# A change to a kernel

A Trainium2 kernel in raw Bass. Each change is traced through the code before it is run; then its result is given, and at the end why.

## The inputs

The reference program's inputs, by name, type and shape:

~~~text
x: float32 [16, 128, 1024]
ctx_4096: float32 [16, 128, 1024]
g_xattn: float32 [1]
g_ffn: float32 [1]
L0_xattn_weight: float32 [128, 128, 3]
L0_ffn_gate_w: float32 [1024, 8]
L0_ffn_up_w: float32 [1024, 2048]
L0_ffn_down_w: float32 [2048, 1024]
L0_ffn_fc1_w: float32 [1024, 512]
L0_ffn_fc2_w: float32 [512, 1024]
L0_ffn_expert_w: float32 [512, 512]
L0_ffn_ln_gamma: float32 [1024]
L0_ffn_ln_beta: float32 [1024]
~~~

## The kernel

This version passes the check below. Parts that the changes do not touch are left out, as marked.

~~~python
from contextlib import ExitStack
import concourse.bass as bass
from concourse import mybir
ALU = mybir.AluOpType
ACT = mybir.ActivationFunctionType
AX = mybir.AxisListType
F32 = mybir.dt.float32
# ... lines 8 to 15 stand in the diff
LOG_ACT = 10
LOG_W = 14
LAT_SHIFT = -15
HID_SHIFT = -45
WX, WG, WF1, WUP, W2E, WDN = range(6)
LO, HI = 0, 1
def flamingo_block(nc, x, ctx, g_xattn, g_ffn, w_xattn, w_gate, w_up, w_down, w_fc1, w_fc2,
                   w_expert, ln_gamma, ln_beta, out):
    B, C, T = x.shape
    INT = w_up.shape[1]
    LAT = w_fc1.shape[1]
    NE = w_gate.shape[1]
    KB = T // P
    IT = INT // P
    LT = LAT // P
    BB = 4
# ... lines 32 to 39 left out
    with ExitStack() as es:
        def sb(name, shape, dt):
            return es.enter_context(nc.sbuf_tensor(name, shape, dt))
# ... lines 43 to 54 left out
        fc1_raw = big[:, (KB - 2) * INT:].rearrange("p (k l) -> p k l", k=KB)
# ... lines 56 to 78 left out
        fc1_junk = home[:, 0:2, :].bitcast(BF16).rearrange("p b (k l) -> p (b k) l", l=LAT)
# ... lines 80 to 83 left out
        scr_a = sb("scr", [P, T], F32)
        sides_a = sb("sides", [P, T + 2], F32)
        side_a = sb("sim_side", [P, T + 2], F32)
        squares = [y[:, :].bitcast(BF16), sides_a[:, 0:T].bitcast(BF16)]
        hbuf = side_a[:, 0:1024].rearrange("p (b t) -> p b t", b=2)
        def as_pairs(buf):
            return buf.bitcast(F16).rearrange("p (s t) -> p s t", s=2)
        spare = [hid[:, 2 * T + (T + 2) * k:2 * T + (T + 2) * (k + 1)] for k in range(5)]
        scr = [scr_a[:, :], spare[3][:, 0:T]]
        fp = [as_pairs(b) for b in (sides_a[:, :], spare[2], spare[0], spare[1])]
        fp_flat = [b.bitcast(F16) for b in (sides_a[:, :], spare[2], spare[0], spare[1])]
        U = [ring_f[:, 0:G, :].bitcast(F16).rearrange("p g (s t) -> p g s t", s=2),
             lgb[:, 0:G * T].bitcast(F16).rearrange("p (g s t) -> p g s t", g=G, s=2)]
        sim_side = [side_a[:, :], spare[4]]
        sim_self = [ring_f[:, 3, :], bet]
        x_buf = [work[:, 0, :], work[:, 1, :], x_tail[:, 0, :], x_tail[:, 1, :]]
        prod_first = [w2_raw[:, 2, :], w2_raw[:, 3, :]]
# ... lines 101 to 106 stand in the diff
            .rearrange("p (s t) -> p s t", s=5)
        sums_0, nrm_0, nt_0 = first_row[:, 0:2, :], first_row[:, 2, :], first_row[:, 3:5, :]
        part = sb("part", [P, 2, BB * CH + 1], F32)
        sums = sb("sums", [P, 72], F32)
        nrm = sb("nrm", [P, 36], F32)
        nt = sb("nt", [P, 2, 36], F32)
        simo = sb("simo", [P, 2, 32], F32)
        g_col = sb("g_col", [P, 2], F32)
        th = sb("th", [P, 2], F32)
        amx = sb("amx", [P, 8], F32)
        fro = sb("fro", [P, LT + IT], F32)
        amr = sb("amr", [P, 8], F32)
        wexp = sb("wexp", [P, 8], I32)
        wsc = sb("wsc", [P, 8], F32)
# ... lines 121 to 124 left out
        mv = sb("mv", [P, 3, 2], F32)
        sd = sb("sd", [P, 3, 4], F32)
        rs = sb("rs", [P, 3, 2], F32)
        LX, L1, LY = range(3)
        st_x = sb("st_x", [P, BB, 2, 6], F32)
        mv_x = sb("mv_x", [P, BB, 2], F32)
        sd_x = sb("sd_x", [P, 4, BB], F32)
        rs_x = sb("rs_x", [P, 2, BB], F32)
        lg = sb("lg", [P, BB, NE], F32)
        top = sb("top", [P, BB, 8], F32)
        rw = sb("rw", [P, BB], F32)
        zeros = sb("zeros", [P, 2], F32)
        psS = ps("psS", [P, T])
        psR = ps("psR", [P, T])
# ... lines 139 to 144 stand in the diff
        small_in = sem("small_in")
        g_in = sem("g_in")
        e_in, f2_in, f1_in, gb_in = sem("e_in"), sem("f2_in"), sem("f1_in"), sem("gb_in")
        upraw_in = [sem(f"upraw_in{k}") for k in range(KB)]
        dnraw_in = [sem(f"dnraw_in{k}") for k in range(IT)]
        x_in = [sem(f"x_in{k}") for k in range(2)]
        x_tail_in = [sem(f"x_tail_in{k}") for k in range(2)]
        ctx_in = sem("ctx_in")
        ctx_first_in = [sem(f"ctx_first_in{k}") for k in range(BB)]
        u_in = [sem(f"u_in{k}") for k in range(2)]
        shift_out = sem("shift_out")
        sim_in = [sem(f"sim_in{k}") for k in range(2)]
        fc1_out = [sem(f"fc1_out{k}") for k in range(LT)]
        ring_in = [sem(f"ring_in{k}") for k in range(NR)]
# ... lines 159 to 162 left out
        amax_rdy, amax_all = sem("amax_rdy"), sem("amax_all")
# ... lines 164 to 184 left out
        f_hi, f_rdy = sem("f_hi"), sem("f_rdy")
        p_done, comb, left_sum = sem("p_done"), sem("comb"), sem("left_sum")
# ... lines 187 to 206 left out
        SCALE_T = 12
# ... lines 208 to 221 left out
        def _(sp):
            def ahead(value):
                return value if isinstance(value, int) else sp.snap(sp.to_reg(value))
            def load_x(m, j, slot):
                sp.dma_start(work[:, slot, :], x[bass.ds(BB * m + j, 1)].rearrange("o p t -> p (o t)"))\
                    .then_inc(x_in[slot], 16)
            def load_ctx(m, j):
# ... lines 229 to 231 left out
                sp.dma_start(scr[0], ctx[bass.ds(q, 1)].rearrange("o p t -> p (o t)"))\
                    .then_inc(ctx_in, 16)
            def store_sims(m):
                sp.wait_ge(simo_rdy, m + 1)
                first = BB * T * m
                sp.dma_start(side_dram[bass.ds(first + 2, BB * T)].rearrange("(c t) -> c t", t=32), simo[:, 0, :])\
                    .then_inc(simrow_out, 16)
                sp.dma_start(self_dram[bass.ds(first, BB * T)].rearrange("(c t) -> c t", t=32), simo[:, 1, :])\
# ... lines 240 to 252 left out
            def sims_into(q, b):
                side = side_dram[bass.ds(q * T + 1, T + 1)].rearrange("(a t) -> a t", a=1)
                same = self_dram[bass.ds(q * T, T)].rearrange("(a t) -> a t", a=1)
                sp.dma_start(sim_side[b][:, 0:T + 1], side.broadcast_to([P, T + 1])).then_inc(sim_in[b], 16)
                sp.dma_start(sim_self[b], same.broadcast_to([P, T])).then_inc(sim_in[b], 16)
            def phase_a_loads(m, j):
# ... lines 259 to 262 left out
                sp.wait_ge(f_rdy, f_count)
# ... lines 264 to 280 left out
            def first_unfold(j):
                sp.wait_ge(f_rdy, j + 1)
# ... lines 283 to 302 left out
            def up_half(n, phase_a, first=False):
                m = n + 1
                for t in range(UT):
                    if t == 0:
                        sp.wait_ge(p_done, 2 * BB * m)
                    if t == G:
                        sp.wait_ge(rs_rdy[L1], BB * m)
                    if t >= NR:
                        sp.wait_ge(up_done, UT * n + t - NR + 1)
                    if first and t < LT:
                        sp.wait_ge(fc1_out[t], 16)
                    elif first:
                        sp.wait_ge(stg_out[t % NR], 16 * ((t - LT) // NR + 1))
                    sp.dma_start(ring_f[:, t % NR, :].bitcast(F16), pair_dram[t])\
                        .then_inc(ring_in[t % NR], 16)
                    if phase_a:
                        if t == NR - 1:
                            sp.wait_ge(tr_done, 2 * BB * m)
                            load_ctx(m, 0)
                            sp.wait_ge(home_rdy, BB * m - 1)
                            load_x(m, 0, 0)
                            if not first:
                                sp.wait_ge(home_rdy, BB * m)
                                load_x(m, 1, 1)
                        for j in range(1, BB):
                            if t == sim_tile(first, j) + (2 if first else 3):
                                load_ctx(m, j)
                if phase_a:
                    store_sims(m)
                    if first:
                        sp.wait_ge(dn_sq, IT)
                        load_x(m, 1, 1)
# ... lines 335 to 352 left out
            sp.dma_start(fc1_raw, w_fc1.rearrange("(k p) l -> p k l", p=P)).then_inc(f1_in, 16)
# ... lines 354 to 366 left out
            up_half(0, True, first=True)
# ... lines 368 to 376 left out
            with sp.Fori(1, NB - 1) as n:
                up_half(n, True)
                for j in range(BB):
                    phase_a_loads(n + 1, j)
            up_half(NB - 1, False)
            sp.wait_ge(out_done, 16 * (B + 1))
        @block.gpsimd
        def _(pool):
# ... lines 385 to 395 left out
            def pad(b):
                for c0, c1 in ((0, 1), (T + 1, T + 3), (2 * T + 3, 2 * T + 4)):
                    pool.tensor_tensor(fp_flat[b][:, c0:c1], zeros[:, 0:c1 - c0], zeros[:, 0:c1 - c0], ALU.add)
# ... lines 399 to 402 left out
            def finish(n, j):
# ... lines 404 to 406 left out
                pool.tensor_tensor(y[:, :], y[:, :], home[:, j, :], ALU.add)
                pool.drain().then_inc(y_fin, 1)
            def keep(m, j):
                pool.wait_ge(rs_rdy[L1], BB * m + j + 1)
                pool.wait_ge(xn_rdy, BB * m + j + 1)
                pool.tensor_tensor(home[:, j, :], work[:, j % 2, :], bet, ALU.add).then_inc(home_rdy, 1)
            def dn_lo(c):
                pool.wait_ge(dn_hi, c + 1)
                pool.tensor_scalar(dn_raw(c), dn_raw(c), wsc[:, WDN:WDN + 1], 1.0, ALU.mult, ALU.mult)
                pool.drain()
                pool.tensor_tensor(dn[:, c, LO, :], dn_raw(c), dn[:, c, HI, :], ALU.subtract)\
                    .then_inc(dn_rdy[1], 1)
            def move_w2():
                for l in range(LT):
                    pool.wait_ge(w2_lo, l + 1)
                    pool.tensor_scalar(w2[:, l, HI, :], hi_tmp[:, l % 2, :], 1.0, 1.0, ALU.mult,
                                       ALU.mult).then_inc(w2_rdy, 1)
# ... lines 424 to 429 stand in the diff
            for b in range(2):
                pool.memset(prod_first[b][:, T - 1:T], 0.0)
            pool.drain()
            pool.memset(pick[:, NR0 - 1:NR0], 1.0)
            pool.affine_select(out=ident[:, :], in_=ident[:, :], compare_op=ALU.not_equal, fill=1.0,
                               base=0, pattern=[[-1, P]], channel_multiplier=1)
            for k in range(4):
                pool.affine_select(out=fold[:, :], in_=fold[:, :], compare_op=ALU.not_equal, fill=1.0,
                                   base=-32 * k, pattern=[[-1, 32]], channel_multiplier=1)
                pool.drain()
            for b in range(BB):
                pad(b)
            pool.drain().then_inc(pads_rdy, 1)
            pool.drain().then_inc(const_rdy, 1)
            for j in range(BB):
                pool.wait_ge(ctx_first_in[j], 16)
                if j >= 2:
                    pool.wait_ge(prod_used, 2 * (j - 2) + 1)
                c = ctx_first[:, j, :]
                pool.tensor_tensor(prod_first[j % 2][:, 0:T - 1], c[:, 0:T - 1], c[:, 1:T], ALU.mult)\
                    .then_inc(prod1, 1)
            for j in range(BB):
# ... lines 452 to 463 stand in the diff
                pool.wait_ge(xn_rdy, j + 1)
                pool.tensor_scalar(home[:, j, :], x_buf[j], 1.0, 1.0, ALU.mult, ALU.mult)\
                    .then_inc(home_rdy, 1)
            for j in range(BB):
                for h in range(2):
                    pool.wait_ge(comb, 2 * j + h + 1)
                    left, same = scr[j % 2][:, 0:HALF], sim_self[j % 2][:, HALF * h:HALF * h + HALF]
                    pool.tensor_tensor(left, left, same, ALU.add).then_inc(left_sum, 1)
# ... lines 472 to 485 stand in the diff
                if first:
                    for c in range(1, 4, 2):
                        dn_lo(c)
                pads(n + 1)
                if first:
                    for c in range(5, IT, 2):
                        dn_lo(c)
                    pool.wait_ge(gb_in, 32)
                    pool.tensor_scalar(gam, gam, th[:, 1:2], 1.0, ALU.mult, ALU.mult)
                    pool.tensor_scalar(bet, bet, th[:, 1:2], 1.0, ALU.mult, ALU.mult)
                    pool.drain()
                    for k in range(BB):
                        pool.tensor_tensor(home[:, k, :], home[:, k, :], bet, ALU.add)
            def down_half(n, phase_a):
                for j in range(BB if phase_a else BB - 1):
                    finish(n, j)
                    if phase_a:
                        keep(n + 1, j)
            up_half(0, first=True)
            down_half(0, True)
            with pool.Fori(1, NB - 1) as n:
                up_half(n)
# ... lines 508 to 510 left out
        def _(act):
# ... lines 512 to 517 left out
            def f_pairs(m, j):
# ... lines 519 to 522 left out
                if first:
                    act.wait_ge(pads_rdy, 1)
                    if j >= 2:
                        act.wait_ge(f_rdy, j - 1)
# ... lines 527 to 542 left out
            def xt_his(m, j, h):
                bank = first_turn_bank(j, h) if isinstance(m, int) and m == 0 else psP[:, h, :]
# ... lines 545 to 547 left out
            def finish(n, j):
# ... lines 549 to 554 left out
                act.dma_start(out[bass.ds(q, 1)].rearrange("o p t -> p (o t)"), y[:, :])\
                    .then_inc(out_done, 16)
            def take_s(n, j, phase_a):
# ... lines 558 to 561 left out
            def up_half(n, phase_a, first=False):
                m = n + 1
                for t in range(UT):
                    if first and t < NR:
                        for it in range(NR * t, NR * t + NR):
                            tile_hi(it)
                            if it > 0:
                                tile_out(it - 1)
                        if t == NR - 1:
                            tile_out(IT - 1)
                    if first and t == LT + 8:
                        for k in range(NR):
                            act.wait_ge(stg_out[k], 16 * (IT // NR))
                    act.wait_ge(up_done, UT * n + t + 1)
                    bank = up_bank[t % NR]
                    if t < LT:
                        act.activation(lat[:, t, 0, :], bank, ACT.Copy, scale=2.0 ** LAT_SHIFT)\
                            .then_inc(l_hi, 1)
                    else:
                        i = IT * n + t - LT
                        buf = hbuf[:, t % 2, :]
                        if t >= LT + 2:
                            act.wait_ge(h_rdy, i - 1)
                        act.activation(buf, bank, ACT.Relu, scale=2.0 ** HID_SHIFT).then_inc(relu_rdy, 1)
                        act.wait_ge(sq_hid, i + 1)
                        act.activation(hT[:, t - LT, 0, :], buf, ACT.Copy).then_inc(h_hi, 1)
                    if phase_a and t == SUMS_T + 1:
                        norms(m)
                    if phase_a and t == LNX_T:
                        std(LX, BB * m)
                    if first:
                        for c in range(*DN_LOAD.get(t, (0, 0))):
                            act.dma_start(dn_raw(c), w_down[P * c:P * c + P, :]).then_inc(dnraw_in[c], 16)
                        for l in range(*W2_SPLIT.get(t, (0, 0))):
                            w2_split_hi(l)
                        for c in range(*DN_SQUARE.get(t, (0, 0))):
                            if c == 0:
                                act.wait_ge(w2_rdy, LT)
                            act.wait_ge(dnraw_in[c], 16)
                            act.activation(hi_tmp[:, 0, :].bitcast(BF16), dn_raw(c), ACT.Square,
                                           accum_out=fro[:, LT + c:LT + c + 1])
                            act.drain().then_inc(dn_sq, 1)
                        for c in range(*DN_SPLIT.get(t, (0, 0))):
                            dn_split_hi(c)
            def w2_split_hi(l):
# ... lines 607 to 609 left out
                act.activation(hi_tmp[:, l % 2, :], w2_raw[:, l, :], ACT.Copy, scale=wsc[:, W2E:W2E + 1])\
                    .then_inc(w2_hi, 1)
            def dn_split_hi(c):
# ... lines 613 to 615 left out
                act.activation(dn[:, c, HI, :], dn_raw(c), ACT.Copy, scale=wsc[:, WDN:WDN + 1])\
# ... lines 617 to 627 left out
            def down_half(n, phase_a, first=False):
                m = n + 1
                for j in range(BB):
                    if phase_a:
# ... lines 632 to 637 left out
                    if phase_a:
# ... lines 639 to 642 left out
                    take_s(n, j, phase_a)
                    if phase_a:
                        for h in range(2):
                            xt_his(m, j, h)
                if phase_a:
# ... lines 648 to 659 left out
            def up_squares(k):
# ... lines 661 to 666 left out
                act.activation(squares[n % 2], up_raw[:, k, :], ACT.Square).then_inc(sq_rdy, 1)
# ... lines 668 to 673 left out
            def w2_squares(l):
                act.drain()
                act.activation(squares[0][:, 0:T], w2_raw[:, l, :], ACT.Square, accum_out=fro[:, l:l + 1])
# ... lines 677 to 679 left out
            def ctx_squares(j):
                act.wait_ge(prod1, j + 1)
                act.activation(ctx_first[:, j, :], ctx_first[:, j, :], ACT.Square).then_inc(prod0, 1)
# ... lines 683 to 685 left out
            ctx_squares(1)
            f_pairs(0, 0)
            ctx_squares(2)
            ctx_squares(3)
            for j in range(1, BB):
                f_pairs(0, j)
            act.wait_ge(s0_rdy, 1)
            act.activation(nrm_0[:, 0:P + 1], sums_0[:, 0, 0:P + 1], ACT.Sqrt).then_inc(nrm_rdy, 1)
            for k in range(LT):
                act.wait_ge(eT_done, k + 1)
                act.activation(ET[:, k, :], up_bank[k], ACT.Copy).then_inc(eT_rdy, 1)
            act.wait_ge(scale_rdy, 1)
            act.wait_ge(wxT_done, 1)
            act.activation(wx[:, :, 0, :], psM[:, 0:G * P].rearrange("p (g o) -> p g o", g=G), ACT.Copy,
# ... lines 700 to 706 stand in the diff
            for t in range(LT):
                act.activation(fc1_staging[:, t, 0], fc1_raw[:, :, P * t:P * t + P], ACT.Copy,
                               scale=wsc[:, WF1:WF1 + 1]).then_inc(fc1_hi, 1)
            for t in range(LT):
                act.wait_ge(fc1_rdy, t + 1)
                act.dma_start(pair_dram[t], fc1_staging[:, t].rearrange("p s k i -> p (s k i)"))\
                    .then_inc(fc1_out[t], 16)
            w2_evac(1)
            for j in range(BB):
                for k in UP_SQ[j]:
                    up_squares(k)
                std(L1, j)
                x1_normal(0, j)
                if j == 0:
# ... lines 721 to 735 left out
            up_half(0, True, first=True)
            down_half(0, True, first=True)
            with act.Fori(1, NB - 1) as n:
                up_half(n, True)
                down_half(n, True)
            up_half(NB - 1, False)
            down_half(NB - 1, False)
        @block.vector
        def _(dve):
            def half_stats(k, src, h):
                dve.bn_stats(st[:, k, h, :], src[:, HALF * h:HALF * h + HALF])
            def stats(k, src, mvk, sdk, halves=(0, 1)):
# ... lines 748 to 752 left out
                dve.tensor_scalar(sdk[:, 0:1], mvk[:, 1:2], LN_EPS, None, ALU.add).then_inc(var_rdy[k], 1)
            def scale_bias(k, q, scale, mvk, sdk, rsk):
# ... lines 755 to 759 left out
                dve.tensor_scalar(sdk[:, 3:4], sdk[:, 3:4], -0.5, 1.5, ALU.mult, ALU.add)
# ... lines 761 to 770 left out
            def sum_products(m, j, which):
# ... lines 772 to 783 left out
                dve.tensor_reduce(part[:, which, CH * j:CH * j + CH],
                                  y[:, :].rearrange("p (c a) -> p c a", a=32), AX.X, ALU.add)
# ... lines 786 to 789 left out
            def cosines(m):
                dve.wait_ge(sums_done, m + 1)
                dve.tensor_copy(sums[:, 0:65], psM[:, 0:65])
# ... lines 793 to 801 left out
                dve.tensor_tensor(a, a, c, ALU.add)
# ... lines 803 to 815 left out
            def first_cosines():
                dve.wait_ge(sums_done, 1)
                for s in range(2):
                    dve.tensor_copy(sums_0[:, s, 0:P], psP[0:NR0, s, 0:P])
# ... lines 820 to 822 left out
                dve.tensor_copy(sums_0[:, 0, P:P + 1], psP[0:NR0, 2, 0:1])
# ... lines 824 to 832 left out
                dve.tensor_tensor(n, n, nt_0[:, 1, 0:P + 1], ALU.add)
# ... lines 834 to 842 left out
                dve.drain().then_inc(simo_rdy, 1)
            def f_los(m, j):
                dve.wait_ge(f_hi, BB * m + j + 1)
                dve.tensor_tensor(fp[0][:, 1, 1:T + 1], scr[0], fp[0][:, 0, 1:T + 1], ALU.subtract)\
                    .then_inc(f_rdy, 1)
            def fc1_los():
                for t in range(LT):
                    dve.wait_ge(fc1_hi, t + 1)
                    dve.scalar_tensor_tensor(out=fc1_staging[:, t, 1], in0=fc1_raw[:, :, P * t:P * t + P],
                                             scalar=wsc[:, WF1:WF1 + 1], in1=fc1_staging[:, t, 0],
                                             op0=ALU.mult, op1=ALU.subtract).then_inc(fc1_rdy, 1)
            def combine(m, j):
                first = isinstance(m, int) and m == 0
                q = BB * m + j
                xr = x_buf[j] if first else work[:, j % 2, :]
                b = j % 2 if first else 0
                if first:
                    dve.wait_ge(sim_in[b], 32 * (j // 2 + 1))
                else:
                    dve.wait_ge(sim_in[0], 32 * (q - 1))
                for h in range(2):
                    t0 = HALF * h
                    dve.wait_ge(p_done, 2 * q + h + 1)
                    xh = xr[:, t0:t0 + HALF]
                    left, right = scr[b][:, 0:HALF], scr[b][:, HALF:T]
                    same = sim_self[b][:, t0:t0 + HALF]
                    dve.scalar_tensor_tensor(out=left, in0=psP[:, 0, :], scalar=c_x,
                                             in1=sim_side[b][:, t0:t0 + HALF], op0=ALU.mult, op1=ALU.mult)
                    dve.scalar_tensor_tensor(out=same, in0=psP[:, 1, :], scalar=c_x, in1=same,
                                             op0=ALU.mult, op1=ALU.mult)
                    dve.scalar_tensor_tensor(out=right, in0=psP[:, 2, :], scalar=c_x,
                                             in1=sim_side[b][:, t0 + 1:t0 + HALF + 1], op0=ALU.mult,
                                             op1=ALU.mult)
                    dve.drain().then_inc(comb, 1)
                    if not first:
                        dve.tensor_tensor(left, left, same, ALU.add)
                    dve.tensor_tensor(xh, xh, right, ALU.add)
# ... lines 880 to 884 left out
                    dve.tensor_tensor(xh, xh, left, ALU.add)
# ... lines 886 to 893 left out
            def x_stats_first():
# ... lines 895 to 903 left out
                dve.tensor_scalar(v, mv_x[:, :, 1], LN_EPS, None, ALU.add)
# ... lines 905 to 912 left out
                dve.tensor_scalar(c, c, -0.5, 1.5, ALU.mult, ALU.add)
# ... lines 914 to 920 left out
            def xt_los(m, j, halves=(0, 1)):
                for h in halves:
                    bank = first_turn_bank(j, h) if isinstance(m, int) and m == 0 else psP[:, h, :]
# ... lines 924 to 927 left out
            def pow2(lo, hi, src, mult, add):
                dve.tensor_scalar(src, src, 2.0 ** -80, None, ALU.max)
                dve.drain()
                dve.tensor_scalar(wexp[:, lo:hi], src.bitcast(I32), mult, add, ALU.mult, ALU.add)
                dve.drain()
                dve.tensor_scalar(wsc[:, lo:hi].bitcast(I32), wexp[:, lo:hi], -2.0 ** 23,
                                  (254 + LOG_W) * 2.0 ** 23, ALU.mult, ALU.add)
                dve.tensor_scalar(wp[:, lo:hi].bitcast(I32), wexp[:, lo:hi], 2.0 ** 23, None, ALU.mult)
                dve.drain()
            def take_r(n, j):
# ... lines 938 to 940 left out
                dve.scalar_tensor_tensor(out=y[:, :], in0=psR[:, :], scalar=rw[:, j:j + 1], in1=y[:, :],
                                         op0=ALU.mult, op1=ALU.add).then_inc(r_evac, 1)
# ... lines 943 to 945 left out
            def routing(n):
                dve.wait_ge(gate_done, n + 1)
                lgp = psM[:, 128:128 + BB * 2 * NE].rearrange("p (j s e) -> p j s e", j=BB, s=2)
                dve.tensor_copy(lg[:, :, :], lgp[:, :, 0, :])
                dve.drain()
                dve.tensor_tensor(lg[:, :, :], lg[:, :, :], lgp[:, :, 1, :], ALU.add)
# ... lines 952 to 955 left out
                dve.tensor_tensor(rw[:, :], top[:, :, 0], top[:, :, 1], ALU.add)
# ... lines 957 to 959 left out
            def w2_split_lo(l):
                dve.wait_ge(w2_hi, l + 1)
                dve.scalar_tensor_tensor(out=w2[:, l, LO, :], in0=w2_raw[:, l, :], scalar=wsc[:, W2E:W2E + 1],
                                         in1=hi_tmp[:, l % 2, :], op0=ALU.mult, op1=ALU.subtract)\
                    .then_inc(w2_lo, 1)
            def dn_lo(c):
                dve.wait_ge(dn_hi, c + 1)
                dve.scalar_tensor_tensor(out=dn[:, c, LO, :], in0=dn_raw(c), scalar=wsc[:, WDN:WDN + 1],
                                         in1=dn[:, c, HI, :], op0=ALU.mult, op1=ALU.subtract)\
                    .then_inc(dn_rdy[0], 1)
            def tile_lo(it):
                dve.wait_ge(stg_hi, it + 1)
                dve.scalar_tensor_tensor(out=staging[:, it % NR, 1, :, :], in0=up_raw[:, :, P * it:P * it + P],
                                         scalar=wsc[:, WUP:WUP + 1], in1=staging[:, it % NR, 0, :, :],
                                         op0=ALU.mult, op1=ALU.subtract).then_inc(stg_rdy, 1)
            def norm_sum(k, c0, c1):
                dve.tensor_reduce(amx[:, k:k + 1], fro[:, c0:c1], AX.X, ALU.add)
# ... lines 977 to 982 stand in the diff
                for t in range(UT):
                    bank = up_bank[t % NR]
                    if first and t < NR:
                        for it in range(NR * t, NR * t + NR):
                            tile_lo(it)
                    if t < LT:
                        dve.wait_ge(l_hi, LT * n + t + 1)
                        dve.scalar_tensor_tensor(out=lat[:, t, 1, :], in0=bank, scalar=2.0 ** LAT_SHIFT,
                                                 in1=lat[:, t, 0, :], op0=ALU.mult, op1=ALU.subtract)\
                            .then_inc(up_evac, 1)
                    else:
                        i = IT * n + t - LT
                        dve.wait_ge(relu_rdy, i + 1)
                        dve.scalar_tensor_tensor(out=hbuf[:, t % 2, :], in0=bank, scalar=0.0,
# ... lines 997 to 999 left out
                    for j in range(BB if phase_a else 0):
# ... lines 1001 to 1006 left out
                    if phase_a and t == SUMS_T + 1:
                        cosines(m)
                    if phase_a and t == LNX_T:
                        x_stats(m, 0)
                    if first and t == SCALE_T - 1:
                        dve.wait_ge(dn_sq, IT)
                        norm_sum(WDN, LT, LT + IT)
                    if first and t == SCALE_T:
                        norm_scale(WDN, 4)
                        dve.tensor_scalar(coef[:, 4:5], wp[:, WUP:WUP + 1], wp[:, WUP:WUP + 1],
                                          wp[:, WDN:WDN + 1], ALU.mult, ALU.mult)
# ... lines 1018 to 1027 left out
            def down_half(n, phase_a, first=False):
                m = n + 1
                for j in range(BB):
                    if phase_a:
# ... lines 1032 to 1038 left out
                    if phase_a:
# ... lines 1040 to 1042 left out
                    if phase_a:
                        xt_los(m, j)
                    if phase_a or j < BB - 1:
# ... lines 1046 to 1048 left out
                if phase_a:
                    y_stats(n, BB - 1)
            def last_rows():
                j = BB - 1
                dve.wait_ge(s_evac, B)
                for h in range(2):
                    yh = y[:, HALF * h:HALF * h + HALF]
                    dve.wait_ge(r_half, h + 1)
                    dve.scalar_tensor_tensor(out=yh, in0=psR[:, HALF * h:HALF * h + HALF],
                                             scalar=rw[:, j:j + 1], in1=yh, op0=ALU.mult, op1=ALU.add)
                    dve.drain()
                    half_stats(LY, y, h)
                normalise(LY, B - 1, y, 1.0, ())
                for h in range(2):
                    cols = slice(HALF * h, HALF * h + HALF)
                    dve.wait_ge(nrm_half, h + 1)
                    dve.tensor_tensor(y[:, cols], y[:, cols], gam[:, cols], ALU.mult)
                    dve.drain()
                    dve.tensor_tensor(y[:, cols], y[:, cols], home[:, j, cols], ALU.add)
                    dve.drain().then_inc(fin_half, 1)
            x_stats_first()
            dve.wait_ge(small_in, 32)
            dve.tensor_reduce(amx[:, WX:WX + 1], wx_raw, AX.X, ALU.max, apply_absolute_value=True)
# ... lines 1072 to 1077 stand in the diff
            dve.tensor_scalar(c_x, wp[:, WX:WX + 1], th[:, 0:1], 2.0 ** -(LOG_ACT + LOG_W), ALU.mult, ALU.mult)
            first_cosines()
            dve.wait_ge(wx_hi, 1)
            dve.scalar_tensor_tensor(out=wx[:, :, 1, :], in0=psM[:, 0:G * P].rearrange("p (g o) -> p g o", g=G),
                                     scalar=wsc[:, WX:WX + 1], in1=wx[:, :, 0, :], op0=ALU.mult,
                                     op1=ALU.subtract).then_inc(wx_rdy, 1)
            dve.wait_ge(gate_hi, 1)
# ... lines 1085 to 1092 stand in the diff
            dve.wait_ge(sq_used, KB)
            dve.tensor_reduce(amx[:, 6:7], psS[:, :], AX.X, ALU.max)
            dve.tensor_reduce(amx[:, 7:8], psR[:, :], AX.X, ALU.max)
            dve.drain().then_inc(norms_read, 1)
            dve.tensor_tensor(amr[:, WUP:WUP + 1], amx[:, 6:7], amx[:, 7:8], ALU.max)
            dve.drain()
            pow2(WUP, WUP + 1, amr[:, WUP:WUP + 1], 2.0 ** -24, 63.5)
            dve.drain().then_inc(scale_rdy, 1)
            xt_los(0, BB - 1)
            dve.wait_ge(w2_sq, LT)
            norm_sum(W2E, 0, LT)
            norm_scale(W2E, 3)
            dve.tensor_scalar(coef[:, 5:6], wp[:, WF1:WF1 + 1], wp[:, W2E:W2E + 1], wp[:, WG:WG + 1],
                              ALU.mult, ALU.mult)
            dve.drain()
            dve.tensor_scalar(c_r, coef[:, 5:6], 2.0 ** -(2 * LOG_ACT + 3 * LOG_W + LAT_SHIFT), None, ALU.mult)
            dve.drain().then_inc(scale_rdy, 1)
            up_half(0, True, first=True)
            down_half(0, True, first=True)
            with dve.Fori(1, NB - 1) as n:
                up_half(n, True)
                down_half(n, True)
            up_half(NB - 1, False)
# ... lines 1116 to 1121 stand in the diff
                pe.matmul(psM[:, 0:32], part[:, 0, 0:n], fold[:, :], start=True, stop=True)
                pe.matmul(psM[:, 32:33], part[:, 0, 1:n + 1], fold[:, 0:1], start=True, stop=True)
                pe.matmul(psM[:, 33:65], part[:, 1, 0:n], fold[:, :], start=True, stop=True)\
                    .then_inc(sums_done, 1)
            def first_sums(j):
                for s in (1, 0):
                    pe.wait_ge(prod1 if s == 1 else prod0, j + 1)
                    src = prod_first[j % 2] if s == 1 else ctx_first[:, j, :]
                    for k in range(KB):
                        row = KB * j + k
                        mm = pe.matmul(psP[0:NR0, s, 0:P], pick[:, NR0 - 1 - row:2 * NR0 - 1 - row],
                                       src[:, P * k:P * k + P], start=(row == 0), stop=(row == NR0 - 1),
                                       skip_group_check=True)
                    mm.then_inc(prod_used, 1)
            def xattn(m, j, h):
# ... lines 1137 to 1139 left out
                if h == 1:
                    pe.wait_ge(comb, 2 * q + 1)
                elif first:
# ... lines 1143 to 1146 left out
                    if j > 0:
                        pe.wait_ge(comb, 2 * j)
# ... lines 1149 to 1152 left out
                for g in range(G):
                    for n, (w, v) in enumerate(((0, 0), (0, 1), (1, 0))):
                        mm = pe.matmul(psP[:, g, :], wx[:, g, w, :], U[b][:, g, v, t0:t0 + HALF],
                                       start=(n == 0), stop=(n == 2))
                mm.then_inc(p_done, 1)
            def turn(m, j):
                pe.wait_ge(xn_rdy, BB * m + j + 1)
                for h in range(2):
                    for k in range(4):
                        mm = pe.transpose(psP[:, h, P * k:P * k + P],
                                          scr[0][:, P * (4 * h + k):P * (4 * h + k) + P], ident[:, :])
                    mm.then_inc(tr_done, 1)
            def turn_first(j, h):
                pe.wait_ge(xn_rdy, j + 1)
                if j == BB - 1 and h == 1:
                    pe.wait_ge(comb, 2 * BB)
                elif j > 0 or h > 0:
                    pe.wait_ge(xt_rdy, 2 * j + h)
                for k in range(4):
# ... lines 1172 to 1178 stand in the diff
                    pe.wait_ge(ring_in[t % NR], 16 * (n * (UT // NR) + t // NR + 1))
                    if t >= NR:
                        pe.wait_ge(up_evac, UT * n + t - NR + 1)
                    elif not (isinstance(n, int) and n == 0):
                        pe.wait_ge(s_evac if t < 2 else r_evac, BB * n)
                    for k in range(KB):
                        for a, b in ((0, 0), (0, 1), (1, 0)):
                            mm = pe.matmul(up_bank[t % NR], ring[:, t % NR, a, k, :], xT[:, k, b, :],
# ... lines 1187 to 1192 stand in the diff
                        quadrant_sums(m)
                if phase_a:
                    pe.wait_ge(simo_rdy, m + 1)
                for j in range(BB):
                    c0 = 128 + 2 * NE * j
                    for k in range(KB):
                        pe.matmul(psM[:, c0:c0 + 2 * NE], xT[:, k, 0, P * j:P * j + P], gate[:, k, :],
                                  start=(k == 0), stop=False, skip_group_check=True)
                        mm = pe.matmul(psM[:, c0:c0 + NE], xT[:, k, 1, P * j:P * j + P], gate[:, k, 0:NE],
                                       start=False, stop=(k == KB - 1), skip_group_check=True)
                mm.then_inc(gate_done, 1)
            def shared(j, i0, i1, first=False):
                for i in range(i0, i1):
                    if first:
# ... lines 1207 to 1223 left out
            def down_half(n, phase_a, first=False):
                m = n + 1
                for j in range(BB):
# ... lines 1227 to 1236 left out
                    if phase_a:
                        xattn(m, j, 0)
                    shared(j, *cuts, first and j == 0)
                    if phase_a:
# ... lines 1241 to 1243 left out
                    shared(j, cuts[1], IT, first and j == 0).then_inc(s_done, 1)
                    if j > 0:
                        pe.wait_ge(r_evac, q)
                    else:
                        pe.wait_ge(up_evac, UT * (n + 1))
                    if not phase_a and j == BB - 1:
                        for h in range(2):
                            routed(j, 0, LT, (h,)).then_inc(r_half, 1)
                        continue
                    routed(j, 0, LT - 1)
                    if phase_a:
                        turn(m, j)
                    routed(j, LT - 1, LT).then_inc(r_done, 1)
            pe.wait_ge(const_rdy, 1)
# ... lines 1258 to 1263 stand in the diff
            mm.then_inc(wxT_done, 1)
            pe.wait_ge(first_col_rdy, 1)
            pe.matmul(psP[0:NR0, 2, 0:1], ident[0:NR0, 1:NR0 + 1], sums_0[:, 0, 0:1], start=True, stop=True)\
                .then_inc(next_col_done, 1)
            pe.wait_ge(e_in, 16)
            for k in range(LT):
                for l in range(LT):
                    mm = pe.transpose(up_bank[k][:, P * l:P * l + P], e_raw[:, l, P * k:P * k + P], ident[:, :])
                mm.then_inc(eT_done, 1)
            def expert_fc2(l):
                pe.wait_ge(eT_rdy, LT)
                pe.wait_ge(f2_in, 16)
                if l >= 2:
                    pe.wait_ge(w2_out, l - 1)
                acc = psS if l % 2 == 0 else psR
                for k in range(LT):
                    for h in range(2):
                        mm = pe.matmul(acc[:, HALF * h:HALF * h + HALF], ET[:, k, P * l:P * l + P],
                                       fc2_raw[:, k, HALF * h:HALF * h + HALF],
                                       start=(k == 0), stop=(k == LT - 1))
                mm.then_inc(w2_done, 1)
            def column_norms(k):
                n = UP_ORDER.index(k)
                pe.wait_ge(sq_rdy, n + 1)
                if n == 0:
                    pe.wait_ge(w2_out, LT)
                for b in range(4):
                    mm = pe.matmul(up_bank[b], ones_b[:, :], squares[n % 2][:, 512 * b:512 * b + 512],
                                   start=(n == 0), stop=(n == KB - 1), skip_group_check=True)
# ... lines 1293 to 1298 stand in the diff
            for j in range(BB):
                if j < BB - 1:
                    xattn(0, j + 1, 0)
                for k in UP_SQ[j]:
                    column_norms(k)
                turn_first(j, 0)
                if j < BB - 1:
                    xattn(0, j + 1, 1)
                for k in UP_SQ_MID[j]:
                    column_norms(k)
                turn_first(j, 1)
                if j == 0:
# ... lines 1311 to 1317 stand in the diff
                down_half(n, True)
            up_half(NB - 1, False)
            down_half(NB - 1, False)
_INS = ["x", "ctx_4096", "g_xattn", "g_ffn", "L0_xattn_weight", "L0_ffn_gate_w", "L0_ffn_up_w",
        "L0_ffn_down_w", "L0_ffn_fc1_w", "L0_ffn_fc2_w", "L0_ffn_expert_w", "L0_ffn_ln_gamma",
        "L0_ffn_ln_beta"]
def kernel(**inputs):
    import numpy as np
    import concourse.bacc as bacc
    from concourse.bass_utils import run_bass_kernel_spmd as run
    nc = bacc.Bacc("TRN2", target_bir_lowering=False, num_devices=1)
    arrays, args = {}, []
    for name in _INS:
        a = np.ascontiguousarray(inputs[name])
# ... lines 1332 to 1337 left out
~~~

## The check

Each version is built for the chip and then run in the instruction-level simulator with its race detector on. The run must end, and the outputs must be finite and agree with the reference within bounds. A version can fail by a data race, a semaphore race, a deadlock, NaN or inf, wrong values, a read of memory that it has not written, or a refusal by the build. The simulator fills memory that was never written with NaN and refuses most reads of bytes that still belong to an earlier tile.

## Change 1, to the kernel above

~~~diff
--- before.py
+++ after.py
@@ -8,8 +8,6 @@
 F16 = mybir.dt.float16
 BF16 = mybir.dt.bfloat16
 I32 = mybir.dt.int32
-RMAX = bass.bass_isa.ReduceOp.max
-RADD = bass.bass_isa.ReduceOp.add
 P = 128
 LN_EPS = 1e-5
 COS_EPS = 1e-8
@@ -101,6 +99,7 @@
         ident = sb("ident", [P, P], F32)
         fold = sb("fold", [P, 32], F32)
         ones_b = sb("ones_b", [P, P], BF16)
+        ones_f = sb("ones_f", [P, P], F32)
         pick = sb("pick", [P, 2 * BB * KB - 1], F32)
         NR0 = BB * KB
         first_row = hid[0:NR0, 2 * T + 5 * (T + 2):2 * T + 5 * (T + 2) + 5 * (P + 2)]\
@@ -139,6 +138,7 @@
         psP = ps("psP", [P, G, HALF])
         psM = ps("psM", [P, 512])
         up_bank = [psS[:, 0:512], psS[:, 512:1024], psR[:, 0:512], psR[:, 512:1024]]
+        norm_at = {WX: psP[:, 2, 8:10], WF1: psM[:, 500:501], W2E: psP[:, 2, 0:1], WDN: psP[:, 2, 1:2]}
         def first_turn_bank(j, h):
             return psP[:, 0, :] if j == BB - 1 and h == 1 else psM[:, :]
         const_rdy = sem("const_rdy")
@@ -424,6 +424,7 @@
             pool.memset(zeros[:, :], 0.0)
             pool.memset(ident[:, :], 0.0)
             pool.memset(ones_b[:, :], 1.0)
+            pool.memset(ones_f[:, :], 1.0)
             pool.memset(fold[:, :], 0.0)
             pool.memset(part[:, :, BB * CH:], 1.0)
             pool.memset(pick[:, :], 0.0)
@@ -452,12 +453,6 @@
                 pool.wait_ge(f_hi, j + 1)
                 pool.tensor_tensor(fp[j][:, 1, 1:T + 1], scr[j % 2], fp[j][:, 0, 1:T + 1], ALU.subtract)\
                     .then_inc(f_rdy, 1)
-                if j == 0:
-                    pool.wait_ge(amax_rdy, 1)
-                    pool.partition_all_reduce(amr[:, WX:WG + 1], amx[:, WX:WG + 1], P, RMAX)\
-                        .then_inc(amax_all, 1)
-            pool.wait_ge(amax_rdy, 2)
-            pool.partition_all_reduce(amr[:, WF1:WF1 + 1], amx[:, WF1:WF1 + 1], P, RADD).then_inc(amax_all, 1)
             def keep_first(j):
                 if j == 2:
                     pool.wait_ge(w2_done, LT)
@@ -472,14 +467,8 @@
                     if j > 0 and h == 0:
                         keep_first(j - 1)
             keep_first(BB - 1)
-            pool.wait_ge(amax_rdy, 3)
-            pool.partition_all_reduce(amr[:, W2E:W2E + 1], amx[:, W2E:W2E + 1], P, RADD).then_inc(amax_all, 1)
             def up_half(n, first=False):
                 for j in range(BB):
-                    if first and j == BB - 1:
-                        pool.wait_ge(amax_rdy, 4)
-                        pool.partition_all_reduce(amr[:, WDN:WDN + 1], amx[:, WDN:WDN + 1], P, RADD)\
-                            .then_inc(amax_all, 1)
                     products(n + 1, j)
                     if first and j == 0:
                         move_w2()
@@ -700,7 +689,8 @@
                            scale=wsc[:, WX:WX + 1]).then_inc(wx_hi, 1)
             act.activation(gate[:, :, 0:NE], gate_raw, ACT.Copy, scale=wsc[:, WG:WG + 1]).then_inc(gate_hi, 1)
             act.wait_ge(f1_in, 16)
-            act.activation(fc1_junk, fc1_raw, ACT.Square, accum_out=amx[:, WF1:WF1 + 1]).then_inc(amax_rdy, 1)
+            act.activation(fc1_junk, fc1_raw, ACT.Square, accum_out=amx[:, WF1:WF1 + 1])
+            act.drain().then_inc(amax_rdy, 1)
             w2_evac(0)
             act.wait_ge(scale_rdy, 2)
             act.wait_ge(part_rdy, 1)
@@ -977,6 +967,8 @@
                 dve.drain().then_inc(amax_rdy, 1)
             def norm_scale(k, turn):
                 dve.wait_ge(amax_all, turn)
+                dve.tensor_copy(amr[:, k:k + 1], norm_at[k])
+                dve.drain()
                 pow2(k, k + 1, amr[:, k:k + 1], 2.0 ** -24, 63.5)
             def up_half(n, phase_a, first=False):
                 m = n + 1
@@ -1072,6 +1064,8 @@
             dve.tensor_reduce(amx[:, WG:WG + 1], gate_raw, AX.XY, ALU.max, apply_absolute_value=True)
             dve.drain().then_inc(amax_rdy, 1)
             dve.wait_ge(amax_all, 1)
+            dve.tensor_copy(amr[:, WX:WG + 1], norm_at[WX])
+            dve.drain()
             pow2(WX, WG + 1, amr[:, WX:WG + 1], 2.0 ** -23, 0.0)
             dve.drain().then_inc(scale_rdy, 1)
             dve.wait_ge(tanh_rdy, 1)
@@ -1085,8 +1079,7 @@
             dve.scalar_tensor_tensor(out=gate[:, :, NE:2 * NE], in0=gate_raw, scalar=wsc[:, WG:WG + 1],
                                      in1=gate[:, :, 0:NE], op0=ALU.mult, op1=ALU.subtract)\
                 .then_inc(gate_w_rdy, 1)
-            dve.wait_ge(amax_all, 2)
-            pow2(WF1, WF1 + 1, amr[:, WF1:WF1 + 1], 2.0 ** -24, 63.5)
+            norm_scale(WF1, 2)
             dve.drain().then_inc(scale_rdy, 1)
             for j in range(BB):
                 combine(0, j)
@@ -1116,6 +1109,10 @@
             down_half(NB - 1, False)
         @block.tensor
         def _(pe):
+            def norm_over_rows(k, n, turn):
+                pe.wait_ge(amax_rdy, turn)
+                pe.matmul(norm_at[k], ones_f[:, :], amx[:, k:k + n], start=True, stop=True,
+                          skip_group_check=True).then_inc(amax_all, 1)
             def quadrant_sums(m):
                 pe.wait_ge(part_rdy, m + 1)
                 n = BB * CH
@@ -1172,7 +1169,7 @@
                     mm = pe.transpose(first_turn_bank(j, h)[:, P * k:P * k + P],
                                       scr[j % 2][:, P * (4 * h + k):P * (4 * h + k) + P], ident[:, :])
                 mm.then_inc(tr_done, 1)
-            def up_half(n, phase_a):
+            def up_half(n, phase_a, first=False):
                 m = n + 1
                 pe.wait_ge(xt_rdy, 2 * BB * m)
                 for t in range(UT):
@@ -1187,6 +1184,8 @@
                                            start=(k == 0 and a == 0 and b == 0),
                                            stop=(k == KB - 1 and a == 1))
                     mm.then_inc(up_done, 1)
+                    if first and t == SCALE_T:
+                        norm_over_rows(WDN, 1, 4)
                     if phase_a and t == SUMS_T:
                         if not (isinstance(n, int) and n == 0):
                             pe.wait_ge(rw_rdy, n)
@@ -1258,6 +1257,7 @@
             for j in range(BB):
                 first_sums(j)
             pe.drain().then_inc(sums_done, 1)
+            norm_over_rows(WX, 2, 1)
             pe.wait_ge(small_in, 32)
             for g in range(G):
                 mm = pe.transpose(psM[:, P * g:P * g + P], wx_raw[:, P * g:P * g + P], ident[:, :])
@@ -1293,6 +1293,7 @@
                 mm.then_inc(sq_used, 1)
             expert_fc2(0)
             xattn(0, 0, 0)
+            norm_over_rows(WF1, 1, 2)
             expert_fc2(1)
             xattn(0, 0, 1)
             expert_fc2(2)
@@ -1311,7 +1312,9 @@
                     expert_fc2(3)
             pe.wait_ge(gate_w_rdy, 1)
             pe.wait_ge(norms_read, 1)
-            up_half(0, True)
+            pe.wait_ge(comb, 2 * BB)
+            norm_over_rows(W2E, 1, 3)
+            up_half(0, True, True)
             down_half(0, True, first=True)
             with pe.Fori(1, NB - 1) as n:
                 up_half(n, True)
~~~

### Trace

1. Hunks in order.
- The `RMAX` and `RADD` names go.
- `ones_f` [P, P] F32 is added, 512 bytes per partition.
- `norm_at` names PSUM columns: WX at psP[:, 2, 8:10], WF1 at psM[:, 500:501], W2E and WDN at psP[:, 2, 0:1] and 1:2.
- Pool memsets `ones_f`.
- Pool loses its waits on `amax_rdy` 1, 2, 3, 4, its four all-reduces and their `amax_all` increments.
- ScalarE moves the second `amax_rdy` increment onto a drain.
- DVE copies `norm_at` to `amr` before the `pow2` of WX and WG and before the one in `norm_scale`.
- PE gains `norm_over_rows` at four places, a wait on `comb` 8, and a `first` flag in `up_half`.

2. Legality. The operands are fp32, stationary `ones_f` [128, 128] and moving `amx[:, k:k + n]` with n = 2 or 1; the output is fp32 in one bank. PE reads SBUF and writes PSUM, and DVE copies PSUM to SBUF. Each is allowed. `ones_f` is written before `pool.drain().then_inc(const_rdy, 1)`, and PE starts with `pe.wait_ge(const_rdy, 1)`. The 512 bytes cannot be summed from the printed allocations.

3. Value for WX and WG. The maximum over partitions becomes a sum over 128 partition maxima, so the result is between 1 and 128 times the old one. `pow2` derives both `wsc` and `wp` from the same `wexp`, so the scaling still cancels. Scaled weights shrink from about 2^14 to no less than about 2^7. The hi fp16 leaves a residual near 2^-4, and the lo fp16 resolves that to about 2^-15, far above fp16's subnormal step. Nothing overflows, and relative precision stays near 2^-22. The other three norms were sums before and remain sums.

4. Banks. psS and psR take two each, psP three, psM one. Bank psP 2 at WX time: `first_sums` writes s = 0, 1 only. PE writes 8:10 after `amax_rdy` 1; DVE copies after `amax_all` 1. The next writer is `psP[0:NR0, 2, 0:1]` behind `first_col_rdy`, raised inside `first_cosines`, which DVE runs after the copy and its drain. The transposes of `wx_raw` use psM. No overlap.

5. Can WX deadlock? PE reaches it after `first_sums(3)`, needing `prod1` 4 and `prod0` 4. Those come from pool and ScalarE; the printed lines of `ctx_squares` wait only on `prod1`, and pool waits `prod_used`. DVE's `amax_rdy` 1 needs `small_in` and `x_stats_first`. Left-out parts of `f_pairs` and `x_stats_first` show no link to `scale_rdy`. Pool's f loop no longer waits on DVE at all. It closes as far as printed.

6. WF1 on psM column 500. Earlier readers are ScalarE's `wx` hi copy and DVE's `wx` lo. ScalarE increments `amax_rdy` to 2 after the hi copy, through a drain. DVE's lo feeds `wx[:, g, 1, :]`, which `xattn(0, 0, 0)` multiplies just before; its wait is in left-out lines, but that operand is required there. The next psM writer is `turn_first(0, 0)` behind `xn_rdy` 1, which follows `combine(0, 0)`, and DVE runs `norm_scale(WF1, 2)` before `combine`. Ordered.

7. Does PE's wait for `amax_rdy` 2 form a cycle? ScalarE needs `scale_rdy` 1, `wxT_done` and `f1_in`, all before `w2_evac(0)`. `expert_fc2(0)` needs `eT_rdy`, raised earlier on ScalarE. `xattn(0, 0, 1)` waits `comb` 1, which DVE raises after the WF1 scale, so that work already depended on `amax_rdy` 2. No cycle.

8. Junk buffer: the WF1 square writes `fc1_junk` = `home[:, 0:2, :]`, and pool's removed wait on `amax_rdy` 2 stood before `keep_first`. `keep_first` still waits `xn_rdy`, which follows `amax_all` 2, itself behind ScalarE's drain. Closed by that chain.

9. W2E at psP[:, 2, 0:1]. Readers of the bank are the combines; `dve.drain().then_inc(comb, 1)` follows the three reads, twice per j, so 8 after the last. `pe.wait_ge(comb, 2 * BB)` matches. `turn_first(3, 1)` sits in psP bank 0. DVE raises `amax_rdy` 3 after `xt_los(0, 3)` and `w2_sq` LT; both depend on ScalarE work ahead of its `up_half`, so PE holding back its first up tile does not visibly block them.

10. WDN. DVE raises `amax_rdy` 4 at t = 11 after `dn_sq` IT. ScalarE at t = 12 would block on `sq_hid` from DVE's t = 12, so all squares must be at t at most 11, needing `up_done` 12. PE has issued t = 0..12 before it waits. DVE at t = 12 waits `relu_rdy`, then `amax_all` 4, which PE supplies directly after tile 12. No cycle. The bank's W2E column was read before `up_half`, so the clear of bits is harmless; the next `xattn` comes in `down_half`, and PE's preceding `up_evac` waits put it after DVE's copy at t = 12.

11. Semaphore counts. `amax_rdy` has two writers: DVE 1, ScalarE 2, DVE 3, DVE 4. ScalarE's follows `scale_rdy` 1, and DVE's third follows `amax_all` 2. `amax_all` has PE alone. Each wait is met by one increment.

12. Pool's removed wait on `amax_rdy` 3 also stood between ScalarE's `w2_squares`, whose junk is `squares[0]`, that is `y`, and `products(1, 0)`. `sum_products` reads `y`, so products may write it. Does another wait cover this? `load_ctx(1, 0)` waits `tr_done` 8, which follows `xn_rdy` 4 from ScalarE's side. If `w2_squares` precedes the last `x1_normal`, the chain holds. The calls of `w2_squares` and the body of `products` are left out, so this stays open without a shown fault.

13. The removed wait on 4 ahead of `products(1, 3)` guarded DN squares, whose junk is `hi_tmp`, not a products buffer. It closes.

14. Weighing: PSUM placement, values and counts all close on printed lines. The riskiest new access is the W2E write into psP bank 2, closed by `pe.wait_ge(comb, 2 * BB)`. The remaining risk is the `y` overlap of step 12, a possible data race. The forecast is a pass.

Verdict before the run: it passes the check (chance of passing: 69 in 100).

### Result

The version failed with a data race.

~~~text
RaceCondition: Single-core race (core 0)
WRITE(scr) without proper synchronization with prior op READ(scr) which is Pool instruction #39, but this WRITE is only synchronized with Pool instructions through #38.
Prior Instruction I-660 :  PL TensorTensor wait:S[f_hi]>=3 out=[dt.float16@hid_set+5123:[[16384, 128], [1, 1024]]] in=[dt.float32@scr_set:[[1024, 128], [1, 1024]], dt.float16@hid_set+4097:[[16384, 128], [1, 1024]]] op=AluOpType.subtract  update:S[f_rdy]++1
Current Instruction I-2045 : DVE TensorScalarPtr wait:S[p_done]>=1 out=[dt.float32@scr_set:[[1024, 128], [1, 512]]] in=[dt.float32@psP_set:[[1536, 128], [1, 512]], dt.float32@coef_set:[[8, 128], [1, 1]], dt.float32@sim_side_set:[[1026, 128], [1, 512]]] op0=AluOpType.mult reverse0=False op1=AluOpType.mult reverse1=False apply_transpose=False is_tensor_scalar_addr=False is_scalar_tensor_tensor=True is_tensor_tensor_scan=False negate_second_output=False 
~~~

## Trying a fix

DVE's first product of `combine(0, 0)`, waiting `p_done` 1, writes `left` in `scr[0]`. Pool #39, behind `f_hi` 3, is the j = 2 subtraction, which still reads `scr[0]`; DVE knows Pool only through #38, j = 1. Formerly `dve.wait_ge(amax_all, 2)` met an increment that Pool issued after all four subtractions. The change moved that increment to PE, so the order went with it. DVE needs `f_rdy` 4 where the old wait stood, which also covers `scr[1]` and what follows `scale_rdy`. A kindred order went too: `amax_all` 3 put DVE after `keep_first(3)`, now given by `home_rdy` 4; Pool's `amax_rdy` 3 put `products(1, 0)` after the squares in `y`, and whether another wait still does rests on left-out lines.

~~~diff
--- before.py
+++ after.py
@@ -468,4 +468,5 @@
                         keep_first(j - 1)
             keep_first(BB - 1)
+            pool.wait_ge(amax_rdy, 3)
             def up_half(n, first=False):
                 for j in range(BB):
@@ -1080,4 +1081,5 @@
                                      in1=gate[:, :, 0:NE], op0=ALU.mult, op1=ALU.subtract)\
                 .then_inc(gate_w_rdy, 1)
+            dve.wait_ge(f_rdy, BB)
             norm_scale(WF1, 2)
             dve.drain().then_inc(scale_rdy, 1)
@@ -1095,4 +1097,5 @@
             dve.wait_ge(w2_sq, LT)
             norm_sum(W2E, 0, LT)
+            dve.wait_ge(home_rdy, BB)
             norm_scale(W2E, 3)
             dve.tensor_scalar(coef[:, 5:6], wp[:, WF1:WF1 + 1], wp[:, W2E:W2E + 1], wp[:, WG:WG + 1],
~~~

`f_rdy` 4 is Pool's j = 3 increment, so both `scr` buffers are free before any combine. Later increments come from DVE after its own wait. `home_rdy` grows only on Pool, and the fourth `amax_rdy` follows the third on DVE, so the counts hold. Each wait restores an order the passing kernel had, so no cycle is expected. No space is used. Left-out aliases behind the old `amax_all` 4 remain the main risk. Chance of passing: 82 in 100.

The patched version passed the check.

The run confirms that the three waits together clear the race; the patched version was not run on a chip. `f_rdy` cures it, though it holds WF1's scaling for the j = 3 subtraction, where, for `scr` alone, waits inside `combine` would do; whether the work behind `scale_rdy` needs the earlier place rests on left-out lines. The waits on `home_rdy` and `amax_rdy`, resting on left-out lines, were not tested alone; the reported accesses come ahead of both in program order, so neither is needed for that race, and Pool again waits for `amax_rdy` 3. The reductions stay on PE.

## Why change 1 failed

The deciding rule, that engines run in parallel and are ordered only through semaphores, is in the Trainium skill's architecture overview. What protected `scr` was Pool's program order ahead of its WF1 all-reduce, carried to DVE by the completion increment. A chip is exposed too: a late Pool could subtract from overwritten `scr` and spoil the lo half. Whether timing would show it is not run.

The trace in hindsight. Step 5 passed over the fault. It noted "Pool's f loop no longer waits on DVE at all" and asked only whether that could deadlock. The opposite direction, DVE's `amax_all` wait as proof of Pool's progress, was not tested. Step 7 looked at the same handoff only for a cycle, step 8 only at `fc1_junk`, and step 11 counted increments without asking which engine's earlier work each carried.

The printed code showed it: `combine` writes `scr[b]`, and its printed waits were `sim_in` and `p_done`. Following those back, `sp.wait_ge(f_rdy, j + 1)` in `first_unfold(0)` vouches for the first subtraction. `act.wait_ge(f_rdy, j - 1)` in `f_pairs(0, 3)`, which DVE follows through `dve.wait_ge(wx_hi, 1)`, vouches for the second. No printed wait vouches for the third, and the message confirms that no left-out one does.

Step 12's suspicion about `y` is not settled: the patched version adds a wait for it, and no run shown tests that wait alone. The reported race was elsewhere, so step 14 ranked the wrong place as the remaining race risk and wrongly forecast a pass.

To carry over. When a semaphore's increment moves from one engine to another, list the earlier reads and writes of the old engine that each waiter relied on, and find another chain of waits for every buffer of theirs that the waiter, or work that it releases, then overwrites, or reads after the old engine wrote it.
